# A change to a kernel

A Trainium2 kernel in raw Bass. Each change is traced through the code before it is run; then its result is given, and at the end why.

## The inputs

The reference program's inputs, by name, type and shape:

~~~text
x: float32 [2, 1024, 256]
ctx_512: float32 [2, 64, 128]
g_xattn: float32 [2]
g_ffn: float32 [2]
L0_xattn_ln1_g: float32 [256]
L0_xattn_ln1_b: float32 [256]
L0_xattn_ln2_g: float32 [256]
L0_xattn_ln2_b: float32 [256]
L0_xattn_a1_wq: float32 [16, 256, 32]
L0_xattn_a1_wk: float32 [16, 256, 32]
L0_xattn_a1_wv: float32 [16, 256, 32]
L0_xattn_a1_li1_w: float32 [512, 256]
L0_xattn_a1_li1_b: float32 [256]
L0_xattn_a1_lnx_g: float32 [256]
L0_xattn_a1_lnx_b: float32 [256]
L0_xattn_a1_lny_g: float32 [256]
L0_xattn_a1_lny_b: float32 [256]
L0_xattn_a1_ln3_g: float32 [256]
L0_xattn_a1_ln3_b: float32 [256]
L0_xattn_a1_li2_w: float32 [256, 1024]
L0_xattn_a1_li2_b: float32 [1024]
L0_xattn_a1_li3_w: float32 [1024, 256]
L0_xattn_a1_li3_b: float32 [256]
L0_xattn_a2_wq: float32 [16, 256, 32]
L0_xattn_a2_wk: float32 [16, 128, 32]
L0_xattn_a2_wv: float32 [16, 128, 32]
L0_xattn_a2_li1_w: float32 [512, 256]
L0_xattn_a2_li1_b: float32 [256]
L0_xattn_a2_lnx_g: float32 [256]
L0_xattn_a2_lnx_b: float32 [256]
L0_xattn_a2_lny_g: float32 [128]
L0_xattn_a2_lny_b: float32 [128]
L0_xattn_a2_ln3_g: float32 [256]
L0_xattn_a2_ln3_b: float32 [256]
L0_xattn_a2_li2_w: float32 [256, 1024]
L0_xattn_a2_li2_b: float32 [1024]
L0_xattn_a2_li3_w: float32 [1024, 256]
L0_xattn_a2_li3_b: float32 [256]
L0_ffn_wqkv: float32 [2, 256, 1536]
L0_ffn_q_scale: float32 [2, 64]
L0_ffn_k_scale: float32 [2, 64]
L0_ffn_wo: float32 [2, 512, 256]
L0_ffn_ln_g: float32 [2, 256]
L0_ffn_ln_b: float32 [2, 256]
L0_ffn_w1: float32 [2, 256, 1364]
L0_ffn_b1: float32 [2, 1364]
L0_ffn_w2: float32 [2, 682, 256]
L0_ffn_b2: float32 [2, 256]
L1_xattn_Wq: float32 [256, 256]
L1_xattn_bq: float32 [256]
L1_xattn_Wk: float32 [128, 256]
L1_xattn_bk: float32 [256]
L1_xattn_Wv: float32 [128, 256]
L1_xattn_bv: float32 [256]
L1_xattn_Wo: float32 [256, 256]
L1_xattn_bo: float32 [256]
L1_ffn_norm_weight: float32 [256]
L1_ffn_router_weight: float32 [16, 256]
L1_ffn_router_bias: float32 [16]
L1_ffn_fc1_weight: float32 [16, 1024, 256]
L1_ffn_fc1_bias: float32 [16, 1024]
L1_ffn_fc2_weight: float32 [16, 256, 1024]
L1_ffn_fc2_bias: float32 [16, 256]
~~~

## The kernel

This version passes the check below. Parts that the changes do not touch are left out, as marked.

~~~python
def build(nc, io, out):
    import concourse.bass as bass
    from concourse import mybir
    from collections import namedtuple
    from contextlib import ExitStack
    F32, F16, BF16, U32, I32 = mybir.dt.float32, mybir.dt.float16, mybir.dt.bfloat16, mybir.dt.uint32, mybir.dt.int32
    ALU = mybir.AluOpType
    ACT = mybir.ActivationFunctionType
    X = mybir.AxisListType.X
    P = 128
    B, N, D = io["x"].shape
    TOK = B * N
    NT = TOK // P
    TPB = N // P
    J = 4
    G = NT // J
    GW = J * P
    KD = D // P
    EPS = 1e-5
    def signals(phase, names, last=True):
        sems = []
        for n in names.split():
            sems.append(nc.alloc_semaphore(f"{phase}_{n.lstrip('@')}"))
            if not n.startswith("@"):
                nc.gpsimd.sem_inc(sems[-1], 1)
        if last:
            nc.all_engine_barrier()
        return namedtuple("Signals", names.replace("@", ""))(*sems)
# ... lines 29 to 31 left out
    def sb(name, shape, dt=F32, where=None):
        return (where or stack).enter_context(nc.sbuf_tensor(name, shape, dt))
    def ps(name, shape, where, dt=F32):
        return where.enter_context(nc.psum_tensor(name, shape, dt))
# ... lines 36 to 39 left out
    with stack:
# ... lines 41 to 45 left out
        gate = sb("gate", [P, 4])
        H1, _, D1 = io["L0_xattn_a1_wq"].shape
        HD = H1 * D1
        MC = HD // P
# ... lines 50 to 70 left out
            def ahead(sp, sem, name, width, norm):
                count = dealt_rows(sp, sem, w1, io[name + "li1_w"], width)
                sp.dma_start(w2[:], io[name + "li2_w"].rearrange("(k p) n -> p k n", p=P)).then_inc(sem, 16)
                sp.dma_start(w3[:], io[name + "li3_w"].rearrange("(k p) n -> p k n", p=P)).then_inc(sem, 16)
                sp.dma_start(b1[:], rows(io[name + "li1_b"])).then_inc(sem, 16)
                sp.dma_start(b3[:], rows(io[name + "li3_b"])).then_inc(sem, 16)
                if norm:
                    sp.dma_start(ng[:], rows(io["L0_xattn_ln2_g"])).then_inc(sem, 16)
                    sp.dma_start(nb[:], rows(io["L0_xattn_ln2_b"])).then_inc(sem, 16)
                with nc.allow_non_contiguous_dma(reason="small vectors by channel"):
                    sp.dma_start(b2[:], chan(io[name + "li2_b"])).then_inc(sem, 16)
                    sp.dma_start(aff[:, 0, :], chan(io[name + "ln3_g"])).then_inc(sem, 16)
                    sp.dma_start(aff[:, 1, :], chan(io[name + "ln3_b"])).then_inc(sem, 16)
                return count + (144 if norm else 112)
# ... lines 85 to 87 left out
        CT, CD = io["ctx_512"].shape[1:]
# ... lines 89 to 98 left out
            def ahead(sp, sem):
                sp.dma_start(y[:], io["ctx_512"].rearrange("b t c -> (b t) c")).then_inc(sem, 16)
                sp.dma_start(wk[:], wk_ap).then_inc(sem, 16)
                sp.dma_start(wv[:], wv_ap).then_inc(sem, 16)
                sp.dma_start(wq[:], wq_ap.rearrange("(k p) n -> p k n", p=P)).then_inc(sem, 16)
                with nc.allow_non_contiguous_dma(reason="small vectors by channel"):
                    if x_affine:
                        sp.dma_start(aff[:, 0, :], chan(x_affine[0])).then_inc(sem, 16)
                        sp.dma_start(aff[:, 1, :], chan(x_affine[1])).then_inc(sem, 16)
                        sp.dma_start(yaff[:, 0:1], chan(y_affine[0])).then_inc(sem, 16)
                        sp.dma_start(yaff[:, 1:2], chan(y_affine[1])).then_inc(sem, 16)
                    if biases:
                        sp.dma_start(bq[:], chan(biases[0])).then_inc(sem, 16)
                        sp.dma_start(bk[:], chan(biases[1])).then_inc(sem, 16)
                if biases:
                    sp.dma_start(bv[:], rows(biases[2])).then_inc(sem, 16)
                return 64 + (64 if x_affine else 0) + (48 if biases else 0)
# ... lines 116 to 134 left out
        with ExitStack() as c:
# ... lines 136 to 161 left out
            with nc.Block() as block:
# ... lines 163 to 194 left out
                def _(pool):
# ... lines 196 to 200 left out
                    pool.affine_select(out=ident[:], in_=ident[:], compare_op=ALU.not_equal, fill=1.0,
                                       base=0, pattern=[[-1, P]], channel_multiplier=1).then_inc(s.ident_done, 1)
# ... lines 203 to 299 left out
                def _(act):
# ... lines 301 to 310 left out
                    def affine(g):
# ... lines 312 to 314 left out
                        for k in range(KD):
                            act.activation(xTs[g % 2][:, k, :], zps[k][:], ACT.Identity, bias=aff[:, 1, k:k + 1],
                                           scale=aff[:, 0, k:k + 1]).then_inc(s.affine_done, 1)
                        for k in range(KD):
                            act.activation(yTs[g % 2][:, k, :], zps[k][:], ACT.Identity, bias=aff[:, 3, k:k + 1],
                                           scale=aff[:, 2, k:k + 1]).then_inc(s.affine_done, 1)
                    def high_part(g, n):
# ... lines 322 to 325 left out
                        act.activation(parts[:, t, 0, m, :], pps[n % 6][:], ACT.Copy,
                                       scale=SCALE1 if t == 0 else 1.0).then_inc(s.hi_done, 1)
# ... lines 328 to 353 left out
                def _(pe):
# ... lines 355 to 364 left out
                    def project(g, n):
                        pe.wait_ge(s.affine_done, g * 4 + (2 if n < 4 else 4))
                        last = g * 12 + n - 6
                        if last >= 0:
                            if last % 12 < 8:
                                pe.wait_ge(s.lo_done, last // 12 * 8 + last % 12 + 1)
                            else:
                                pe.wait_ge(s.v_done, last // 12 * 4 + last % 12 - 7)
                        if g == 0 and n % 4 == 0:
                            pe.wait_ge((s.wq_in, s.wk_in, s.wv_in)[n // 4], 16)
                        for k in range(KD):
                            if n < 4:
                                mm = pe.matmul(pps[n % 6][:], wq[:, k, n * P:(n + 1) * P], xTs[g % 2][:, k, :],
                                               start=(k == 0), stop=(k == KD - 1))
                            elif n < 8:
                                mm = pe.matmul(pps[n % 6][:], wk[:, k, (n - 4) * P:(n - 3) * P], yTs[g % 2][:, k, :],
                                               start=(k == 0), stop=(k == KD - 1))
                            else:
                                mm = pe.matmul(pps[n % 6][:], yTs[g % 2][:, k, (n - 8) * P:(n - 7) * P], wv[:, k, :],
                                               start=(k == 0), stop=(k == KD - 1))
                        mm.then_inc(s.proj_done, 1)
# ... lines 386 to 392 left out
        with ExitStack() as c:
# ... lines 394 to 399 left out
            after = sb("after", [P, P], F32, c)
# ... lines 401 to 406 left out
            HB = N // 2
# ... lines 408 to 429 left out
            with nc.Block() as block:
# ... lines 431 to 586 left out
                def _(pool):
                    pool.memset(after[:], 0.0).then_inc(s.cleared, 1)
                    pool.wait_ge(s.cleared, 1)
                    pool.affine_select(out=after[:], in_=after[:], compare_op=ALU.is_ge, fill=1.0,
                                       base=0, pattern=[[1, P]], channel_multiplier=-1).then_inc(s.after_ready, 1)
# ... lines 592 to 603 left out
                        pool.tensor_tensor(blk, blk, after[:], ALU.mult).then_inc(s.masked, 1)
            release(s)
# ... lines 606 to 612 stand in the diff
            NW = HQ * CT
            NP2 = H // 2
            WIDE = 2 * DK
            NC = P // WIDE
# ... lines 617 to 625 stand in the diff
                nmax = sb(phase + "nmax", [P, 2, H], F32, c)
                NPB = 4
                prob = sb(phase + "prob", [P, NPB, H * CT], F32, c)
                pT = sb(phase + "pT", [P, 2, H * CT], F32, c)
                total = sb(phase + "total", [P, 2, H], F32, c)
                rinv = sb(phase + "rinv", [P, 2, H], F32, c)
                sps = [ps(f"{phase}s{i}", [P, H * CT], c) for i in range(2)]
                zps = ps(phase + "z_ps", [P, KD * P], c)
# ... lines 634 to 640 stand in the diff
                QPAIR = sum(1 for n in range(LEAD_Q + 1) if n % J < MC)
                def z_bank(t):
                    return ops[:, 0:KD * P] if t % 2 and t < ZPAIR else zps[:]
                def q_bank(n):
                    return tps[:] if chunk(n) % 2 and chunk(n) < QPAIR else qps[:]
                def live(t):
                    return 0 <= t < NT
                def chunk(n):
                    return n // J * MC + n % J
                def asked(n):
                    return live(n) and n % J < MC
                START = -LEAD_X - 1
                HALF, HH = P // 2, HQ // 2
# ... lines 654 to 657 left out
                def spot(r):
                    m, place = 2 * r // HQ, 2 * r % HQ
                    return (place // HH * MC * HH + m * HH + place % HH) // 2
# ... lines 661 to 667 stand in the diff
                            pool.wait_ge(s.x_moments, t - ready + 1)
                            pool.tensor_scalar(xvar[:, t:t + 1], xmo[:, t, 1:2], EPS, None, ALU.add).then_inc(s.x_var, 1)
                            pool.wait_ge(s.x_var, t - ready + 1)
                            pool.tensor_tensor(xrs[:, t:t + 1], xvar[:, t:t + 1], power[:, 0:1], ALU.pow).then_inc(s.x_rstd, 1)
                        def share(t):
                            pool.wait_ge(s.rinv_done, t + 1)
                            for half in range(2):
# ... lines 675 to 684 stand in the diff
                    def _(dve):
                        def statistics(t):
                            r = t % AHEAD
                            dve.bn_stats(xst[:, r, :], src(t)).then_inc(s.x_stats, 1)
                            dve.wait_ge(s.x_stats, t - ready + 1)
                            dve.bn_aggr(xmo[:, t, :], xst[:, r, :]).then_inc(s.x_moments, 1)
                        def normalise(t):
# ... lines 692 to 695 left out
                            dve.tensor_scalar(z[:, t % 2, :], src(t), xmo[:, t, 0:1], xrs[:, t:t + 1],
                                              ALU.subtract, ALU.mult).then_inc(s.z_done, 1)
                        def heads(buf):
                            return buf.rearrange("p (h t) -> p h t", h=H)
                        def top(t):
# ... lines 701 to 705 left out
                            dve.tensor_tensor(heads(prob[:, t % NPB, :]), heads(sps[t % 2][:]),
                                              nmax[:, t % 2, :].unsqueeze(2).to_broadcast([P, H, CT]),
# ... lines 708 to 725 left out
                    def _(act):
# ... lines 727 to 731 left out
                        def exponent(t):
                            act.wait_ge(s.prob_ready, t + 1)
                            act.activation(prob[:, t % NPB, :], prob[:, t % NPB, :], ACT.Exp, scale=scale).then_inc(s.exp_done, 1)
                        def outputs(t):
                            act.wait_ge(s.pv_done, t + 1)
# ... lines 737 to 742 stand in the diff
                            if g >= 2:
                                act.wait_ge(s.q_done, (g - 1) * MC)
                            act.copy(xT[:, g % 2, :, j * P:(j + 1) * P],
                                     z_bank(t).rearrange("p (k t) -> p k t", k=KD)).then_inc(s.xT_done, 1)
                        def queries(n):
# ... lines 748 to 751 left out
                            if biases:
                                act.activation(qT[:, g % 2, m, :], q_bank(n), ACT.Identity, bias=bq[:, m:m + 1]).then_inc(s.qT_done, 1)
                            else:
                                act.copy(qT[:, g % 2, m, :], q_bank(n)).then_inc(s.qT_done, 1)
                        for it in range(START, NT - 3):
# ... lines 757 to 763 left out
                                inputs(it + LEAD_X)
                            if live(it - 1):
# ... lines 766 to 771 stand in the diff
                        exponent(NT - 2)
                        exponent(NT - 1)
# ... lines 774 to 782 stand in the diff
                        outputs(NT - 1)
                    @block.tensor
                    def _(pe):
                        def turn_probs(t, half):
                            pe.wait_ge(s.shared, 2 * t + half + 1)
                            if t == 0 and half == 0:
                                pe.wait_ge(s.qT_done, QPAIR)
# ... lines 790 to 799 left out
                            for r in range(NP2 // 2):
                                at = (half * NP2 // 2 + r) * P
                                mm = pe.transpose(turned(t, half)[:, r * P:(r + 1) * P], prob[:, t % NPB, at:at + P], ident[:])
                            mm.then_inc(s.p_turned, 1)
                        def turn_z(t):
                            pe.wait_ge(s.z_done, t + 1)
                            if t >= 2:
                                pe.wait_ge(s.xT_done, t - 1 if t <= ZPAIR else t)
# ... lines 808 to 810 left out
                        def project(n):
                            g, m = n // J, n % J
                            pe.wait_ge(s.xT_done, J * g + J)
                            if chunk(n) >= 2:
                                pe.wait_ge(s.qT_done, chunk(n) - 1 if chunk(n) < QPAIR else chunk(n))
                            for k in range(KD):
                                mm = pe.matmul(q_bank(n), wq[:, k, m * P:(m + 1) * P], xT[:, g % 2, k, :],
                                               start=(k == 0), stop=(k == KD - 1))
                            mm.then_inc(s.q_done, 1)
                        def weigh(t):
                            b = t // TPB
                            pe.wait_ge(s.pT_done, 2 * t + 2)
                            if t == 0:
                                pe.wait_ge(s.xT_done, ZPAIR)
                            else:
                                pe.wait_ge(s.out_done, t)
                            for m in range(MC):
                                for a in range(NC):
                                    r = a * MC + m
                                    mm = pe.matmul(ops[a * WIDE:(a + 1) * WIDE, m * P:(m + 1) * P],
# ... lines 831 to 836 stand in the diff
                            if t >= 2:
                                pe.wait_ge(s.prob_ready, t - 1)
                            for m in range(MC):
                                for e in range(2):
                                    at = (e * MC + m) * HH * CT
                                    mm = pe.matmul(sps[t % 2][:, at:at + HH * CT],
# ... lines 843 to 846 left out
                        for it in range(START, NT - 3):
# ... lines 848 to 851 left out
                            if asked(it + LEAD_Q):
                                project(it + LEAD_Q)
                            if live(it - 1):
                                turn_probs(it - 1, 1)
                            if live(it + LEAD_S):
# ... lines 857 to 869 stand in the diff
                        weigh(NT - 1)
# ... lines 871 to 873 left out
        INNER = HL * DL
# ... lines 875 to 878 left out
        wo = ores[:, 3, :].rearrange("p (m n) -> p m n", n=D)
# ... lines 880 to 882 left out
        def attention_ahead(l):
            def load(sp, sem):
# ... lines 885 to 889 left out
                sp.dma_start(wo, io["L0_ffn_wo"][l].rearrange("(m p) n -> p m n", p=P)).then_inc(sem, 16)
                return 96
            return load
        def tails_and_cross(weights, cross):
            w1, w2, w3, b1, b3, ng, nb, b2, aff = weights
# ... lines 895 to 897 left out
            H = H1
# ... lines 899 to 902 left out
            HALF, HH = P // 2, HQ // 2
            AHEAD, NPB = 4, 4
            LEAD_X, LEAD_Q, LEAD_S = 11, 7, 3
            with ExitStack() as c:
# ... lines 907 to 973 left out
                with nc.Block() as block:
# ... lines 975 to 986 left out
                    def _(pool):
                        def base(w, g, j):
                            if g > 0 and j == 0:
                                pool.wait_ge(w.x1_done, g * 2)
                            if w is s2 and g == 0 and j == 0:
                                pool.wait_ge(s2.w_in, W_IN)
                                pool.wait_ge(s1.x1_done, G * 2)
                            pool.tensor_tensor(xb[:, j, :], x0res[:, g * J + j, :], b1[:], ALU.add).then_inc(w.base_done, 1)
# ... lines 995 to 1060 left out
                        def share(t):
# ... lines 1062 to 1066 left out
                        def advance(w, g):
                            first_sums(w, g)
                            if g + 1 < G:
                                bases(w, g + 1)
                            second_sums(w, g)
                            if g + 1 < G:
                                inverse1(w, g + 1)
# ... lines 1074 to 1298 left out
                    def _(act):
                        def normed(w, g):
# ... lines 1301 to 1305 left out
                            for k in range(KD):
                                act.wait_ge(w.z_turned, g * KD + k + 1)
                                act.activation(zT[:, k, :], tps[k], ACT.Identity, bias=aff[:, 1, k:k + 1],
                                               scale=aff[:, 0, k:k + 1]).then_inc(w.zT_done, 1)
# ... lines 1310 to 1501 left out
                        def project(n):
                            g, m = n // J, n % J
                            pe.wait_ge(s.xT_done, J * g + J)
                            if n == 0:
                                pe.wait_ge(s1.x1_done, G * 2)
                            else:
                                pe.wait_ge(s.qT_done, n)
                            for k in range(KD):
                                mm = pe.matmul(qbank[:], wq[:, k, m * P:(m + 1) * P], xT[:, g % 2, k, :],
                                               start=(k == 0), stop=(k == KD - 1))
                            mm.then_inc(s.q_done, 1)
# ... lines 1513 to 1636 left out
            def ahead(sp, sem, l):
                full = (NF - 1) * P
                w1_rows = io["L0_ffn_w1"][l].rearrange("(k p) n -> p k n", p=P)
                for n in range(2):
                    sp.dma_start(w1[:, :, n * full:(n + 1) * full], w1_rows[:, :, n * HID:n * HID + full]).then_inc(sem, 16)
                with nc.allow_non_contiguous_dma(reason="the last channels of values and gates"):
                    for n in range(2):
                        at = 2 * full + n * P // 2
                        sp.dma_start(w1[:, :, at:at + HID - full], w1_rows[:, :, n * HID + full:(n + 1) * HID]).then_inc(sem, 16)
                sp.dma_start(w2[:, 0:NF - 1, :], io["L0_ffn_w2"][l, 0:full, :].rearrange("(k p) n -> p k n", p=P)).then_inc(sem, 16)
                sp.dma_start(w2[0:HID - full, NF - 1, :], io["L0_ffn_w2"][l, full:HID, :]).then_inc(sem, 16)
                sp.dma_start(b2[:], rows(io["L0_ffn_b2"][l])).then_inc(sem, 16)
                with nc.allow_non_contiguous_dma(reason="small vectors by channel"):
                    for n in range(2):
                        sp.dma_start(b1[:, n, 0:NF - 1], chan(io["L0_ffn_b1"][l, n * HID:n * HID + full])).then_inc(sem, 16)
                        sp.dma_start(b1[n * P // 2:n * P // 2 + HID - full, n, NF - 1:NF],
                                     io["L0_ffn_b1"][l, n * HID + full:(n + 1) * HID].unsqueeze(1)).then_inc(sem, 16)
                    sp.dma_start(aff[:, 0, :], chan(io["L0_ffn_ln_g"][l])).then_inc(sem, 16)
                    sp.dma_start(aff[:, 1, :], chan(io["L0_ffn_ln_b"][l])).then_inc(sem, 16)
                return 208
# ... lines 1657 to 1659 left out
        HB = N + 1
# ... lines 1661 to 1663 left out
        def depth_layers(weights, ffn_ahead, x3_weights, x3_ahead, context):
# ... lines 1665 to 1667 left out
            with ExitStack() as c:
# ... lines 1669 to 1733 left out
                with nc.Block() as block:
# ... lines 1735 to 1794 left out
                        def base(w, g):
                            if g > 0:
                                pool.wait_ge(w.x_done, g * 2)
                            for j in range(J):
                                pool.tensor_tensor(xb[:, j, :], x0res[:, g * J + j, :], b2[:], ALU.add).then_inc(w.base_done, 1)
# ... lines 1800 to 2052 left out
                    def _(act):
# ... lines 2054 to 2082 left out
                        def shifted(t):
                            b, at = t // TPB, t % TPB * P
# ... lines 2085 to 2087 left out
                        def normed(w, g):
                            if g > 0:
                                act.wait_ge(w.ag_done, g * NF)
                            for k in range(KD):
                                act.wait_ge(w.z_turned, g * KD + k + 1)
                                act.activation(zT[:, k, :], tps(g)[k][:], ACT.Identity, bias=aff[:, 1, k:k + 1],
                                               scale=aff[:, 0, k:k + 1]).then_inc(w.zT_done, 1)
# ... lines 2095 to 2143 left out
                    def _(pe):
                        def shifted_rows(t, k):
                            at = t // TPB * HB + t % TPB * P
# ... lines 2147 to 2224 left out
                        def project_out(t):
                            pe.wait_ge(s.o_done, t + 1)
                            pe.wait_ge(s.h_done, min(t + LEAD_X + 1, NT))
                            for m in range(INNER // P):
                                mm = pe.matmul(bz[:, 0:D], oT[:, m * P:(m + 1) * P], wo[:, m, :],
                                               start=(m == 0), stop=(m == INNER // P - 1))
                            mm.then_inc(s.wo_done, 1)
# ... lines 2232 to 2277 left out
                        def project(w, g, j):
                            if g > 0 and j % 2 == 0:
                                pe.wait_ge(w.x_done, g * 2 - 1 + j // 2)
                            for f, (f0, n) in enumerate(FCH):
                                if j == 0:
                                    pe.wait_ge(w.h_done, g * NF + f + 1)
                                mm = pe.matmul(p3[j // 2][:, j % 2, :], uT[0:n, f, j * P:(j + 1) * P], w2[0:n, f, :],
                                               start=(f == 0), stop=(f == NF - 1))
                            mm.then_inc(w.p3_done, 1)
                        for l in range(DEPTH):
# ... lines 2288 to 2313 left out
                            for g in range(G):
# ... lines 2315 to 2324 left out
                                for j in range(J):
                                    if g + 1 < G or l + 1 == DEPTH:
                                        project(w, g, j)
# ... lines 2328 to 2331 left out
        D3 = D // H3
        MC3 = D // P
        x3_ctx = ExitStack()
        biases3 = (io["L1_xattn_bq"], io["L1_xattn_bk"], io["L1_xattn_bv"])
        x3_weights, x3_ahead = cross_weights("x3", D, None, None, io["L1_xattn_Wq"], io["L1_xattn_Wk"], io["L1_xattn_Wv"],
                                             biases3, x3_ctx)
        HQ3 = P // D3
        probs = sb("la_pr_x3kblk", [P, HL, 2 * P], F32, x3_ctx)
        vblk3 = sb("x3vblk", [P, B, H3 // 2, 2, D3], F32, x3_ctx)
        x3mo = sb("x3xmo", [P, NT, 2], F32, x3_ctx)
        x3var = sb("x3xvar", [P, NT], F32, x3_ctx)
        x3rs = sb("x3xrs", [P, NT], F32, x3_ctx)
        x3_ready = NT - J
        with ExitStack() as weights_stack:
            ffn, ffn_ahead = ffn_weights(weights_stack)
            depth_layers(ffn, ffn_ahead, x3_weights, x3_ahead, (probs, vblk3, x3mo, x3var, x3rs, x3_ready))
        kblk3 = probs[:].rearrange("p h t -> p (h t)").rearrange("p (b m q t) -> p b m q t", b=B, m=MC3, t=CT)
        r_ctx = ExitStack()
# ... lines 2350 to 2355 stand in the diff
        rw = sb("r_rw", [P, KD, 2, 2 * E], F32, r_ctx)
        rb = sb("r_rb", [P, 1], F32, r_ctx)
        pick = sb("r_pick", [P, 3 * P + E + 1], F32, r_ctx)
        def router_ahead(sp, sem):
            count = dealt_rows(sp, sem, wo, io["L1_xattn_Wo"], 2 * D3)
            sp.dma_start(bo[:], rows(io["L1_xattn_bo"])).then_inc(sem, 16)
            sp.dma_start(nw[:], rows(io["L1_ffn_norm_weight"])).then_inc(sem, 16)
            sp.dma_start(rw[:], io["router_wT"].rearrange("(k p) h n -> p k h n", p=P)).then_inc(sem, 16)
            sp.dma_start(rb[:], io["router_b8"].unsqueeze(1)).then_inc(sem, 16)
# ... lines 2365 to 2371 stand in the diff
        assert CAP == P
        token_rows = nc.dram_tensor("token_rows", (TOK, D), F32).ap()
# ... lines 2374 to 2387 left out
        over = sb("k_over", [P, 2, CAP], F32, moe)
# ... lines 2389 to 2395 stand in the diff
            coef = sb("r_coef", [P, G, J], F32, c)
# ... lines 2397 to 2415 left out
            ahead = sb("k_ahead", [P, 1], F32, c)
# ... lines 2417 to 2423 left out
            tps = [ps(f"r_t{i}", [P, GW], c) for i in range(2)]
            p1 = [ps(f"r_p{i}", [P, 2, D], c) for i in range(4)]
# ... lines 2426 to 2432 stand in the diff
                        "@over_done @counted @placed @summed @room_done @ahead_done @eq_done @first_done @left_done @take_done @mine_done "
                        "@bits_done @rest_done @used_done @laned @moved_done @dealt @idx_done")
            with nc.Block() as block:
                @block.sync
                def _(sp):
                    for r in range(RING):
                        sp.dma_start(w1e[:, r, :, :], io["fc1_T"][r].rearrange("(k p) f -> p k f", p=P)).then_inc(s.next_in, 16)
                        sp.dma_start(w2e[:, r, :, :], io["fc2_T"][r].rearrange("(k p) c -> p k c", p=P)).then_inc(s.next_in, 16)
                    for g in range(G):
# ... lines 2442 to 2448 stand in the diff
                    sp.dma_start(b2e[:].rearrange("p e c -> p (e c)"),
                                 io["L1_ffn_fc2_bias"].rearrange("e c -> (e c)").unsqueeze(0).to_broadcast([P, E * D])).then_inc(s.next_in, 16)
                    sp.wait_ge(s.rows_out, 16 * G)
                    sp.wait_ge(s.base_out, 16)
                    sp.wait_ge(s.next_in, 32 + 32 * RING)
                @block.gpsimd
                def _(pool):
                    def base(g):
                        for j in range(J):
                            pool.tensor_tensor(xres[:, g * J + j, :], xres[:, g * J + j, :], gbo[:], ALU.add).then_inc(s.base_done, 1)
                    def coefficients(g):
                        pool.wait_ge(s.moments, g * J + J)
# ... lines 2461 to 2475 stand in the diff
                        pool.indirect_dma_start(out=xe[:, e, :], out_offset=None, in_=token_rows,
                                                in_offset=bass.IndirectOffsetOnAxis(ap=idxT[:, e:e + 1], axis=0)).then_inc(x_in[e], 16)
# ... lines 2478 to 2491 stand in the diff
                            dve.bn_aggr(mom[:, g, j, :], stat[:, j, :]).then_inc(s.moments, 1)
                        if g >= 2:
                            dve.wait_ge(s.row_done, (g - 1) * J)
                        for j in range(J):
                            dve.wait_ge(s.moments, g * J + j + 1)
                            dve.scalar_tensor_tensor(out=h[:, g % 2, j, :], in0=xres[:, g * J + j, :], scalar=mom[:, g, j, 0:1],
                                                     in1=nw[:], op0=ALU.subtract, op1=ALU.mult).then_inc(s.h_done, 1)
# ... lines 2499 to 2505 left out
                    def share_out(g):
# ... lines 2507 to 2512 left out
                        dve.tensor_tensor(row[:, g, :, D:ROW].rearrange("p (h q) e -> p q h e", h=2),
# ... lines 2514 to 2520 stand in the diff
                    shift(0)
                    advance(3)
# ... lines 2523 to 2547 left out
                    def merge(level, src, n):
                        dve.tensor_copy(back[0:n, :], src[n:2 * n, ::-1]).then_inc(s.reversed, 1)
                        dve.wait_ge(s.reversed, level + 1)
                        dve.tensor_tensor(mrg[0][0:n, :], src[0:n, :], back[0:n, :], ALU.max).then_inc(s.merged, 1)
# ... lines 2552 to 2615 left out
                    H = CAP // 2
                    dve.scalar_tensor_tensor(out=lane[0][:, H:], in0=place[:], scalar=pick[:, 3 * P + E:3 * P + E + 1], in1=used[:],
                                             op0=ALU.add, op1=ALU.mult).then_inc(s.laned, 1)
                    for n in range(7):
# ... lines 2620 to 2625 left out
                        dve.tensor_tensor(moved[:], a[:, H - sh:H - sh + CAP], a[:, H:], ALU.subtract).then_inc(s.moved_done, 1)
# ... lines 2627 to 2636 left out
                def _(act):
                    def rows_ready(g):
                        act.wait_ge(s.coef_done, g + 1)
                        for j in range(J):
                            act.wait_ge(s.h_done, g * J + j + 1)
                            act.activation(row[:, g, j, 0:D], h[:, g % 2, j, :], ACT.Copy,
                                           scale=coef[:, g, j:j + 1]).then_inc(s.row_done, 1)
                    def turned_rows(g):
                        if g >= 2:
                            act.wait_ge(s.lgT_done, g - 1)
                        for k in range(KD):
                            act.wait_ge(s.row_turned, g * KD + k + 1)
                            act.copy(xT[:, g % 2, k, :], tps[k][:]).then_inc(s.xT_done, 1)
# ... lines 2650 to 2663 left out
                            turned_rows(g + 1)
                        exponent(g)
# ... lines 2666 to 2673 stand in the diff
                            for k in range(KD):
                                mm = pe.matmul(p1[g % 2 * 2 + j // 2][:, j % 2, :], ores[:, t // TPB * MC3 + k, at:at + P], wo[:, k, :],
                                               start=(k == 0), stop=(k == KD - 1))
                            mm.then_inc(s.p1_done, 1)
                    def turn_rows(g):
                        pe.wait_ge(s.row_done, g * J + J)
                        if g > 0:
                            pe.wait_ge(s.xT_done, g * KD)
# ... lines 2682 to 2685 left out
                    def route(g):
                        pe.wait_ge(s.xT_done, g * KD + KD)
# ... lines 2688 to 2694 left out
                    def turn_logits(g):
                        pe.wait_ge(s.lgT_out, g + 1)
                        if g > 0:
                            pe.wait_ge(s.shifted, g)
                        q = slice(32 * g, 32 * g + 32)
# ... lines 2700 to 2718 stand in the diff
                    pe.wait_ge(s.shifted, G)
# ... lines 2720 to 2722 left out
        with ExitStack() as c:
# ... lines 2724 to 2741 left out
            bx = [ps(f"bx{i}", [P, D], c) for i in range(2)]
            bh = [ps(f"bh{i}", [P, FC, P], c) for i in range(2)]
            by = [ps(f"by{i}", [P, D], c) for i in range(2)]
            p_in = [nc.alloc_semaphore(f"e_p_in{i}") for i in range(E)]
            s = signals("e", "@w_in0 @w_in1 @w_in2 @w_in3 @turned @xT_done @fc1_done @gelu_done "
# ... lines 2747 to 2910 left out
def shape_constants(tokens=1024, dim=64, window=128):
# ... lines 2912 to 2916 left out
    base = ((half + np.float32(0.4 * dim)) / np.float32(1.4 * dim)).astype(np.float32)
    power = (t - tokens // 2) / np.float32(window // 2)
    scale = (base[None, :] ** power[:, None]).astype(np.float32)
# ... lines 2920 to 2930 left out
    before = same & (seg[:, None] < seg[None, :])
# ... lines 2932 to 2935 left out
def kernel(**inputs):
# ... lines 2937 to 2957 left out
    for name, a in given.items():
        arrays["in_" + name] = a
        io[name] = nc.dram_tensor("in_" + name, a.shape, mybir.dt.from_np(a.dtype), kind="ExternalInput").ap()
# ... lines 2961 to 2963 left out
~~~

## The check

Each version is built for the chip and then run in the instruction-level simulator with its race detector on. The run must end, and the outputs must be finite and agree with the reference within bounds. A version can fail by a data race, a semaphore race, a deadlock, NaN or inf, wrong values, a read of memory that it has not written, or a refusal by the build. The simulator fills memory that was never written with NaN and refuses most reads of bytes that still belong to an earlier tile.

## Change 1, to the kernel above

~~~diff
--- before.py
+++ after.py
@@ -606,7 +606,7 @@
         release(landed)
         qkctx.close()
         vctx.close()
-        def cross_attention(phase, H, DK, src, res, weights, context, biases, scale, ahead):
+        def cross_attention(phase, H, DK, src, res, weights, context, following, biases, scale, ahead):
             W = H * DK
             MC = W // P
             HQ = P // DK
@@ -617,9 +617,11 @@
             LEAD_X, LEAD_Q, LEAD_S = 9, 5, 3
             _, wq, _, _, _, _, bq, _, _ = weights
             kblk, vblk, xmo, xvar, xrs, ready = context
+            wo, bo, gbo, carried, loads = following
             with ExitStack() as c:
                 AHEAD = 4
                 xst = sb(phase + "xst", [P, AHEAD, 6], F32, c)
+                share_of = sb(phase + "share", [P, 2, D], F32, c)
                 z = sb(phase + "z", [P, 2, D], F32, c)
                 xT = sb(phase + "xT", [P, 2, KD, GW], F32, c)
                 qT = sb(phase + "qT", [P, 2, MC, GW], F32, c)
@@ -630,17 +632,17 @@
                 total = sb(phase + "total", [P, 2, H], F32, c)
                 rinv = sb(phase + "rinv", [P, 2, H], F32, c)
                 sps = [ps(f"{phase}s{i}", [P, H * CT], c) for i in range(2)]
-                zps = ps(phase + "z_ps", [P, KD * P], c)
+                zps = ps(phase + "z_ps", [P, 512], c)
                 qps = ps(phase + "q_ps", [P, GW], c)
                 ops = ps(phase + "o_ps", [P, 512], c)
                 tps = ps(phase + "t_ps", [P, 512], c)
-                s = signals(phase, "@next_in @x_stats @x_moments @x_var "
+                s = signals(phase, "@next_in @gbo_done @base_done @w_done @w_out @advanced @x_stats @x_moments @x_var "
                             "@x_rstd @z_done @z_turned @xT_done @q_done @qT_done @scores @max_done @prob_ready @exp_done "
                             "@p_turned @pT_done @pv_done @totalled @rinv_done @shared @out_done")
                 ZPAIR = LEAD_X - 1
                 QPAIR = sum(1 for n in range(LEAD_Q + 1) if n % J < MC)
                 def z_bank(t):
-                    return ops[:, 0:KD * P] if t % 2 and t < ZPAIR else zps[:]
+                    return ops[:, 0:KD * P] if t % 2 and t < ZPAIR else zps[:, 0:KD * P]
                 def q_bank(n):
                     return tps[:] if chunk(n) % 2 and chunk(n) < QPAIR else qps[:]
                 def live(t):
@@ -661,7 +663,8 @@
                 with nc.Block() as block:
                     @block.sync
                     def _(sp):
-                        sp.wait_ge(s.next_in, ahead(sp, s.next_in))
+                        assert ahead(sp, s.next_in) == loads
+                        sp.wait_ge(s.next_in, loads)
                     @block.gpsimd
                     def _(pool):
                         def inverse_deviation(t):
@@ -675,10 +678,24 @@
                                 part = prob[:, t % NPB, half * 512:(half + 1) * 512].rearrange("p (h t) -> p h t", h=H // 2)
                                 pool.tensor_tensor(part, part, rinv[:, t % 2, half * H // 2:(half + 1) * H // 2].unsqueeze(2)
                                                    .to_broadcast([P, H // 2, CT]), ALU.mult).then_inc(s.shared, 1)
+                        def base(t):
+                            pool.wait_ge(s.z_done, t + 1)
+                            pool.tensor_tensor(src(t), src(t), gbo[:], ALU.add).then_inc(s.base_done, 1)
+                        def advance(t):
+                            pool.wait_ge(s.base_done, t + 1)
+                            pool.wait_ge(s.w_out, t + 1)
+                            pool.tensor_tensor(src(t), src(t), share_of[:, t % 2, :], ALU.add).then_inc(s.advanced, 1)
+                        pool.wait_ge(s.next_in, loads)
+                        pool.tensor_scalar(gbo[:], bo[:], gate[:, 1:2], None, ALU.mult).then_inc(s.gbo_done, 1)
+                        pool.wait_ge(s.gbo_done, 1)
+                        for t in range(carried):
+                            base(t)
                         for t in range(ready, LEAD_X + AHEAD):
                             inverse_deviation(t)
                         for t in range(NT):
                             share(t)
+                            if 8 <= t < 8 + carried:
+                                advance(t - 8)
                             if live(t + LEAD_X + AHEAD):
                                 inverse_deviation(t + LEAD_X + AHEAD)
                     @block.vector
@@ -737,6 +754,12 @@
                             at = t % TPB * P
                             act.copy(res[:, t // TPB * MC:(t // TPB + 1) * MC, at:at + P],
                                      ops[:, 0:MC * P].rearrange("p (m t) -> p m t", m=MC)).then_inc(s.out_done, 1)
+                        def output_share(t):
+                            act.wait_ge(s.w_done, t + 1)
+                            if t >= 2:
+                                act.wait_ge(s.advanced, t - 1)
+                            act.activation(share_of[:, t % 2, :], zps[:, t % 2 * D:(t % 2 + 1) * D], ACT.Copy,
+                                           scale=gate[:, 1:2]).then_inc(s.w_out, 1)
                         def inputs(t):
                             g, j = t // J, t % J
                             act.wait_ge(s.z_turned, t + 1)
@@ -766,6 +789,8 @@
                                 evacuate(it - 1, 1)
                             if asked(it + LEAD_Q):
                                 queries(it + LEAD_Q)
+                            if 7 <= it < 13:
+                                output_share(it - 7)
                         evacuate(NT - 4, 0)
                         outputs(NT - 5)
                         evacuate(NT - 4, 1)
@@ -774,9 +799,11 @@
                         evacuate(NT - 3, 0)
                         outputs(NT - 4)
                         evacuate(NT - 3, 1)
+                        output_share(6)
                         evacuate(NT - 2, 0)
                         outputs(NT - 3)
                         evacuate(NT - 2, 1)
+                        output_share(7)
                         evacuate(NT - 1, 0)
                         outputs(NT - 2)
                         evacuate(NT - 1, 1)
@@ -831,6 +858,18 @@
                                                    vblk[:, b, r, :, :].rearrange("p q d -> p (q d)"),
                                                    pT[:, t % 2, spot(r) * P:(spot(r) + 1) * P], start=True, stop=True)
                             mm.then_inc(s.pv_done, 1)
+                        def project_out(t):
+                            if t == 0:
+                                pe.wait_ge(s.xT_done, NT)
+                                pe.wait_ge(s.next_in, loads)
+                            pe.wait_ge(s.out_done, t + 1)
+                            if t >= 2:
+                                pe.wait_ge(s.w_out, t - 1)
+                            at = t % TPB * P
+                            for k in range(MC):
+                                mm = pe.matmul(zps[:, t % 2 * D:(t % 2 + 1) * D], res[:, t // TPB * MC + k, at:at + P], wo[:, k, :],
+                                               start=(k == 0), stop=(k == MC - 1))
+                            mm.then_inc(s.w_done, 1)
                         def score(t):
                             b, g, j = t // TPB, t // J, t % J
                             pe.wait_ge(s.qT_done, MC * (g + 1))
@@ -857,13 +896,17 @@
                                 score(it + LEAD_S)
                             if live(it - 1):
                                 weigh(it - 1)
+                            if 7 <= it < 13:
+                                project_out(it - 7)
                         for t in (NT - 4, NT - 3):
                             turn_probs(t, 0)
                             turn_probs(t, 1)
                         weigh(NT - 4)
                         weigh(NT - 3)
+                        project_out(6)
                         turn_probs(NT - 2, 0)
                         turn_probs(NT - 2, 1)
+                        project_out(7)
                         turn_probs(NT - 1, 0)
                         weigh(NT - 2)
                         turn_probs(NT - 1, 1)
@@ -2350,6 +2393,10 @@
         E = io["L1_ffn_router_bias"].shape[0]
         wo = sb("r_wo", [P, KD, D], F32, r_ctx)
         bo = sb("r_bo", [P, D], F32, r_ctx)
+        gbo = sb("r_gbo", [P, D], F32, r_ctx)
+        CARRIED = 8
+        FIRST = CARRIED // J
+        ROUTER_LOADS = 16 * (P // (2 * D3)) + 80
         nw = sb("r_nw", [P, D], F32, r_ctx)
         SEG = P // E
         SEGW = TOK // SEG
@@ -2365,7 +2412,7 @@
             sp.dma_start(pick[:], io["pick"]).then_inc(sem, 16)
             return count + 80
         cross_attention("x3", H3, D3, lambda t: xres[:, t, :], ores, x3_weights,
-                        (kblk3, vblk3, x3mo, x3var, x3rs, x3_ready), biases3, D3 ** -0.5, router_ahead)
+                        (kblk3, vblk3, x3mo, x3var, x3rs, x3_ready), (wo, bo, gbo, CARRIED, ROUTER_LOADS), biases3, D3 ** -0.5, router_ahead)
         FE = io["L1_ffn_fc1_bias"].shape[1]
         CAP = max(1, -(-TOK // E))
         ROW = D + E
@@ -2389,7 +2436,6 @@
         used = sb("k_used", [P, CAP], F32, moe)
         least = sb("k_least", [P, 1], F32, moe)
         with ExitStack() as c:
-            gbo = sb("r_gbo", [P, D], F32, c)
             stat = sb("r_stat", [P, J, 6], F32, c)
             mom = sb("r_mom", [P, G, J, 2], F32, c)
             var = sb("r_var", [P, G, J], F32, c)
@@ -2426,7 +2472,7 @@
             plg = ps("r_lgps", [P, J, E], c)
             plt = ps("r_ltps", [P, SEGW], c)
             sums = p1[0][:, 0, 0:3]
-            s = signals("r", "@zeroed @base_out @gbo_done @base_done @p1_done @x_done @stats @moments @var_done "
+            s = signals("r", "@zeroed @base_out @base_done @p1_done @x_done @stats @moments @var_done "
                         "@coef_done @h_done @row_done @row_turned @xT_done @lgT_done @lgT_out @lg_turned "
                         "@top_done @shifted @exp_done @den_done @rden_done @probs_done @rows_out "
                         "@next_in @best_done @found @removed @reversed @merged @sorted @in_blocks @met @low_done @low_turned @least0 @spread "
@@ -2442,7 +2488,7 @@
                         sp.wait_ge(s.row_done, g * J + J)
                         sp.dma_start(token_rows.rearrange("(t p) c -> p t c", p=P)[:, g * J:(g + 1) * J, :],
                                      row[:, g, :, 0:D]).then_inc(s.rows_out, 16)
-                    sp.wait_ge(s.x_done, G * J)
+                    sp.wait_ge(s.x_done, G * J - CARRIED)
                     sp.dma_start(out.rearrange("b (t p) c -> p (b t) c", p=P), xres[:]).then_inc(s.base_out, 16)
                     with nc.allow_non_contiguous_dma(reason="biases by channel"):
                         sp.dma_start(b1e[:], io["L1_ffn_fc1_bias"].rearrange("e (k p) -> p e k", p=P)).then_inc(s.next_in, 16)
@@ -2461,15 +2507,12 @@
                         pool.tensor_scalar(var[:, g, :], mom[:, g, :, 1], 1.0 + EPS, EPS * EPS, ALU.mult, ALU.add).then_inc(s.var_done, 1)
                         pool.wait_ge(s.var_done, g + 1)
                         pool.tensor_tensor(coef[:, g, :], var[:, g, :], power[:, 0:J], ALU.pow).then_inc(s.coef_done, 1)
-                    pool.wait_ge(s.gbo_done, 1)
-                    base(0)
+                    base(FIRST)
                     for i in range(2):
                         pool.memset(lane[i][:, 0:CAP // 2], 0.0).then_inc(s.zeroed, 1)
-                    base(1)
+                    base(FIRST + 1)
                     for g in range(G):
                         coefficients(g)
-                        if g + 2 < G:
-                            base(g + 2)
                     pool.wait_ge(s.idx_done, 1)
                     pool.wait_ge(s.rows_out, 16 * G)
                     for e in range(2):
@@ -2478,14 +2521,15 @@
                 @block.vector
                 def _(dve):
                     def advance(g):
-                        for j in range(J):
+                        for j in range(J if g >= FIRST else 0):
                             t = g * J + j
-                            dve.wait_ge(s.p1_done, g * J + j // 2 * 2 + 2)
-                            dve.wait_ge(s.base_done, t + 1)
+                            dve.wait_ge(s.p1_done, t // 2 * 2 + 2 - CARRIED)
+                            dve.wait_ge(s.base_done, t + 1 - CARRIED)
                             dve.scalar_tensor_tensor(out=xres[:, t, :], in0=p1[g % 2 * 2 + j // 2][:, j % 2, :], scalar=gate[:, 1:2],
                                                      in1=xres[:, t, :], op0=ALU.mult, op1=ALU.add).then_inc(s.x_done, 1)
                         for j in range(J):
-                            dve.wait_ge(s.x_done, g * J + j + 1)
+                            if g >= FIRST:
+                                dve.wait_ge(s.x_done, g * J + j + 1 - CARRIED)
                             dve.bn_stats(stat[:, j, :], xres[:, g * J + j, :]).then_inc(s.stats, 1)
                         for j in range(J):
                             dve.wait_ge(s.stats, g * J + j + 1)
@@ -2514,7 +2558,6 @@
                                           ex[:].rearrange("p (q h) e -> p q h e", h=2),
                                           rden[:].rearrange("p (q h) -> p q h", h=2).unsqueeze(3).to_broadcast([P, 2, 2, E]),
                                           ALU.mult).then_inc(s.probs_done, 1)
-                    dve.tensor_scalar(gbo[:], bo[:], gate[:, 1:2], None, ALU.mult).then_inc(s.gbo_done, 1)
                     advance(0)
                     advance(1)
                     advance(2)
@@ -2666,8 +2709,6 @@
                 @block.tensor
                 def _(pe):
                     def project(g):
-                        if g >= 2:
-                            pe.wait_ge(s.x_done, (g - 1) * J)
                         for j in range(J):
                             t = g * J + j
                             at = t % TPB * P
@@ -2700,19 +2741,16 @@
                         for j in range(SEGW // P):
                             mm = pe.transpose(plg[:, 2 * j:2 * j + 2, :], logits[q, j * P:(j + 1) * P], ident[q, q])
                         mm.then_inc(s.lg_turned, 1)
-                    project(0)
-                    project(1)
-                    project(2)
+                    project(FIRST)
+                    project(FIRST + 1)
                     turn_rows(0)
                     for g in range(G):
                         route(g)
-                        if g == 0:
-                            project(3)
                         if g + 1 < G:
                             turn_rows(g + 1)
                         turn_logits(g)
                     pe.wait_ge(s.counted, 1)
-                    pe.wait_ge(s.x_done, G * J)
+                    pe.wait_ge(s.x_done, G * J - CARRIED)
                     pe.matmul(p1[0][:, 0, 0:2], pick[:, 0:P], cnt[:], start=True, stop=True)
                     pe.matmul(p1[0][:, 0, 2:3], pick[:, P:2 * P], cnt[:, 0:1], start=True, stop=True).then_inc(s.summed, 1)
                     pe.wait_ge(s.laned, 8)
~~~

### Trace

1. The diff in order.
- `cross_attention` gains `following`, unpacked as wo, bo, gbo, carried, loads.
- New `share_of` [P,2,D]; `zps` grows to [P,512]; new semaphores gbo_done, base_done, w_done, w_out, advanced; `z_bank` is sliced.
- SP asserts its load count.
- Pool: `gbo`, `base(t)`, `advance(t)` on `src(t)` = xres.
- ACT: `output_share(t)`, zps half to share_of. PE: `project_out(t)`, res and wo to a zps half.
- Outer code: gbo moves to r_ctx; CARRIED = 8, FIRST = 2, ROUTER_LOADS.
- Router phase: gbo_done goes, x_done/base_done/p1_done are offset by 8, base/project and the update of xres in advance skip groups 0 and 1, and the wait in `project` goes.

2. Sizes. The tail calls `project(0..3)`, so G = 4 and NT = 16. `affine_done` counts 4 per group, so KD = 2 and D = 256. Halves of 512 in prob give H*CT = 1024. Banks: two sps at 2 each, plus zps, qps, ops, tps, total 8. A bank is 2 KiB, and zps [P,512] fp32 is exactly one. The `[P,256]` zps would leave the 512-wide tensors straddling if not bank-placed, so the larger shape fits. SBUF adds 2 KiB for share_of and 1 KiB of gbo during attention; the total cannot be formed.

3. Does the assert hold? `count + 80` must equal `16 * (P // (2*D3)) + 80`. `dealt_rows` is left out. One DMA per 32-row block (D3 = 16) gives 64 + 80 = 144. The five visible single loads make 80; nothing printed contradicts the 64.

4. Pool start. It waits for all loads, so bo has landed before `gbo` reads it; `gbo_done` 1 orders gbo before base. gate is long written. Pool touches only SBUF, and the operands are [P,1] scalar and full tiles. Legal.

5. Does `base(t)` overwrite xres before its readers? For t = 0..7 it waits `z_done >= t+1`, the increment on `normalise`, which reads src(t). `statistics` is for tiles from ready = 12, so tiles 0..7 are not read again by it. Can the wait block the pool in a cycle? normalise(7) comes at it = -3 and needs z_turned and xT_done of earlier tiles. Tiles 0..7 use moments already prepared in `context`, not `inverse_deviation(12)`. No cycle in the printed lines.

6. `project_out(0)` at it = 7. The last z tile is 15 at it = 6, by `inputs(it + LEAD_X)`. The wait `xT_done >= 16` puts every ACT read of zps before the write. `out_done >= 1` covers res: ACT's tail shows outputs running near it-2, so outputs(5) is issued by it = 7. `next_in` 144 covers wo. Each output has k = 0 with start and k = 1 with stop, issued together, so the start of the other half clears bits only after the former group has ended; its data stay.

7. share_of slots. output_share(2) writes slot 0 after `advanced >= 1`, i.e. advance(0). advance(0) follows share(8) and waits `w_out >= 1`. The middle trip t = 4: output_share(4) at it = 11 waits advanced 3, i.e. advance(2) after share(10); that needs exponent(10), issued at it = 9. Tail: output_share(6) needs advanced 5, advance(4) after share(12); output_share(7) needs 6, advance(5) after share(13), whose exponent is at it = 12. advance(6) after share(14) waits w_out 7, which needs project_out(6), placed after weigh(13) and needing no share(15). advance(7) after share(15) needs output_share(7), before evacuate(15,0). No deadlock.

8. zps is a single bank with two halves. Does PE write one half while ACT reads the other? The Trainium skill's PSUM page says two engines on one bank and quadrant collide even at disjoint columns. `project_out(t)` waits only `w_out >= t-1`, i.e. share t-2, so share t-1 needs another edge. In the loop, project_out(t) at it = t+7 follows weigh(t+6), which waits `pT_done >= 2(t+6)+2`. That is evacuate(t+6,1), which ACT issues after output_share(t-1) of the preceding iteration; the same page calls the ACT queue strict FIFO. t = 1: weigh(7) waits 16, after output_share(0). t = 5: weigh(11) waits 24, after output_share(4). project_out(6) follows weigh(13), pT_done 28, and output_share(5) lies before that.

9. project_out(7) is different: it comes after turn_probs(14,0) and turn_probs(14,1), not after weigh(14). Its own wait is w_out 6, output_share(5). output_share(6) is issued after evacuate(13,1). If turn_probs(14,1) waits for evacuate(14,0) (pT_done 29), the edge exists; if it waits only for 28, none exists. Those bank waits (790 to 799) and `turned` are left out. In time, turn_probs(14,1) needs shared 30, the second half of share(14), and pool issues it after advance(5) and two 512-wide two-input operations. output_share(6) follows share(13) through one turn, evacuation, weigh(13) and a short projection. It likely ends earlier, but this is timing and not an order. The columns are disjoint, so no value is overwritten. The point stays open.

10. Router. project(2) uses p1[0], p1[1]; project(3) uses p1[2], p1[3], so the removed reuse wait has no reuse left. p1_done at t = 8: 8//2*2+2-8 = 2; t = 15: 14+2-8 = 8. base_done at t = 8 is 1, at 15 is 8. x_done for g = 3, j = 3 is 16-8 = 8, and PE, SP wait `G*J - CARRIED` = 8. The sums in p1[0] come after that. For groups 0 and 1 xres was completed by pool advances before the phase ended; the stage boundary orders it.

11. stat reuse in advance(0), advance(1): the bn_aggr reads of group 0 are waited through `moments` in the h loop before group 1's bn_stats. base(2), base(3) precede coefficients(0) and need nothing from DVE, so no cycle. The arithmetic stays x + gate*bo + gate*(o·wo).

12. Forecast. Counts, residual order and slot waits close. The riskiest access is project_out(7) against output_share(6) in the zps bank; in the loop the pT_done wait in weigh closes the like pair, while in the tail it rests on unprinted waits or on the shared(14) delay. A bank conflict there is the main way to fail; a pass is somewhat more likely.

Verdict before the run: it passes the check (chance of passing: 63 in 100).

### Result

The version failed with a data race.

~~~text
PsumBankConflict: PSUM bank conflict (core 0): Activation READ(x3z_ps) and the earlier PE WRITE(x3z_ps) both use PSUM bank 4, partitions 0-31, and nothing orders them: the earlier instruction is PE instruction #6756 and engine Activation is only synchronized with PE instructions through #6746.
Prior Instruction I-20445 :  PE Matmult out=[dt.float32@x3z_ps_set+256:[[512, 128], [1, 256]]] in=[dt.float32@r_wo_set+256:[[512, 128], [1, 256]], dt.float32@ores_set+1920:[[8192, 128], [1, 128]]] start_tensor_calc=False stop_tensor_calc=True tile_size=(128, 128) tile_position=(0, 0)  update:S[x3_w_done]++1
Current Instruction I-19885 : ACT Activation wait:S[x3_advanced]>=5 out=[dt.float32@x3share_set:[[512, 128], [1, 256]]] in=[dt.float32@x3z_ps_set:[[512, 128], [1, 256]], 0, dt.float32@gate_set+1:[[4, 128], [1, 1]], 0] func=ActivationFunctionType.Copy  update:S[x3_w_out]++1
~~~

## Trying a fix

Step 9 found it: the write at x3z_ps+256 (ores 1920, so t = 7) is project_out(7), and the Activation waiting for advanced 5 is output_share(6). The wait w_out 6 stops one share short; project_out(t) has to wait for w_out t, which replaces indirect orders everywhere.

~~~diff
--- before.py
+++ after.py
@@ -864,6 +864,6 @@
                                 pe.wait_ge(s.next_in, loads)
                             pe.wait_ge(s.out_done, t + 1)
-                            if t >= 2:
-                                pe.wait_ge(s.w_out, t - 1)
+                            if t >= 1:
+                                pe.wait_ge(s.w_out, t)
                             at = t % TPB * P
                             for k in range(MC):
~~~

Waiting for w_out 7 puts output_share(6) before project_out(7). That share needs w_done 7 and advance(4), which follows share(12); none of these needs project_out(7), so no cycle appears. In the loop the awaited share belongs to the preceding trip. No count or space changes. What remains is the router phase, which the stopped run likely never reached, and the unprinted bank choice in `turned`; a pass is clearly likelier. Chance of passing: 87 in 100.

The patched version passed the check.

The run confirms that `s.w_out` at t orders `project_out(t)` after `output_share(t - 1)`, without a cycle; it was not run on a chip. It cures the fault and gives up only the overlap of `project_out(7)` with `output_share(6)`. "replaces indirect orders everywhere" is false: `pT_done` in `weigh` stays and already ordered the loop. Placing `project_out(7)` after `weigh(NT - 2)` would likely do too, untested.

## Why change 1 failed

The rule comes from the Trainium skill's PSUM page: TensorE and ScalarE may not use one bank and quadrant at once, even at disjoint columns. Before the change only `turn_z` wrote `zps`; its `xT_done` wait, t - 1 while `ops` took the odd tiles and t afterwards, covered every earlier read of that bank.

On a chip an overlap would raise the collision error and may corrupt the read, per that page; no chip run shows it.

The trace in hindsight. Step 9 found the very pair, then set it aside: "It likely ends earlier". In the run the PE write came first. Steps 9 and 12 also let waits that are not printed carry hope of an edge. The waits printed for the tail, `shared` 30, `out_done` 8 and `w_out` 6, hold no edge, and that should have weighed against a pass; that lines 790 to 799 hold none either is shown only by the message. ACT issues `exponent(NT - 2)`, `exponent(NT - 1)` and only then, after the evacuations, `output_share(6)`, so `shared` 30 can be met with that read still pending.

Step 9's remark that disjoint columns mean "no value is overwritten" misses the page's warning that colliding reads mostly get wrong data. Step 2's conditional worry that a `[P,256]` `zps` would leave other tensors straddling banks does not apply; the kernel above has `KD * P` and passes. Step 8's loop argument holds; the patched version still keeps both halves in one bank, but its new wait applies in the loop as well as in the tail, so its pass alone does not test that argument.

To carry over. When a double buffer is made from two column halves of one PSUM bank, and its writer and reader are different engines, each write and the read of the other half must be ordered too, either one first, by a wait of its own or through another wait. Check this at each call in the unrolled tail, where a wait that ordered the loop may be absent.
